# A change to a kernel

A Trainium2 kernel in raw Bass. Each change is traced through the code before it is run; then its result is given, and at the end why.

## The inputs

From the reference program:

~~~python
kernel_name = 'mk_sandwich_d1_jaxref_r8_1482c4'
_drawn_inputs = setup_inputs
def setup_inputs(seed: int=0):
    np.random.seed(seed)
    _w = jnp.asarray
    def _L0_attn_setup():
        import jax, jax.numpy as jnp
        import numpy as np
        B, N, E = (2, 256, 256)
        H, D = (16, 128)
        BASE = 10000.0
        def rope(t, offset=0):
            d = t.shape[-1]
            pos = jnp.arange(t.shape[1], dtype=jnp.float32) + offset
            inv = BASE ** (-jnp.arange(0, d, 2, dtype=jnp.float32) / d)
            ang = pos[:, None] * inv[None, :]
            cos = jnp.cos(ang)[None, :, None, :]
            sin = jnp.sin(ang)[None, :, None, :]
            t1, t2 = (t[..., :d // 2], t[..., d // 2:])
            return jnp.concatenate([t1 * cos - t2 * sin, t2 * cos + t1 * sin], axis=-1)
        key = jax.random.key(seed)
        ks = jax.random.split(key, 6)
        s = lambda k, shape, fan: jax.random.normal(k, shape, jnp.float32) / np.sqrt(fan)
        return {'x': jax.random.normal(ks[0], (B, N, E), jnp.float32), 'Wq': s(ks[1], (H * D, E), E), 'Wkv': s(ks[2], (2 * D, E), E), 'Wkvh': s(ks[3], (2 * H, E), E), 'Wg': s(ks[4], (2 * H, E), E), 'Wout': s(ks[5], (E, H * D), H * D)}
    _L0_attn_in = _L0_attn_setup()
    def _L0_ffn_setup():
        import jax, jax.numpy as jnp
        import numpy as np
        GROUP_SIZE = 64
        def ternary_quant(w_fp32, g=GROUP_SIZE):
            w = w_fp32.astype(jnp.bfloat16)
            w_g = w.reshape(-1, g)
            scale = jnp.clip(jnp.mean(jnp.abs(w_g), axis=-1, keepdims=True), 1e-08, None)
            q = jnp.clip(jnp.round(w_g / scale), -1, 1)
            w_hat = (q * scale).reshape(w.shape)
            return w + jax.lax.stop_gradient(w_hat - w)
        def rms_norm(x):
            eps = jnp.finfo(x.dtype).eps.astype(jnp.float32)
            xf = x.astype(jnp.float32)
            inv = jax.lax.rsqrt(jnp.mean(xf * xf, axis=-1, keepdims=True) + eps)
            return (xf * inv).astype(x.dtype)
        key = jax.random.key(seed)
        k1, k2, k3 = jax.random.split(key, 3)
        B, S, D = (2, 256, 256)
        H = 4 * D
        x = jax.random.normal(k1, (B, S, D), dtype=jnp.float32).astype(jnp.bfloat16)
        w_gate_up = jax.random.normal(k2, (2 * H, D), dtype=jnp.float32) * 0.02
        w_proj = jax.random.normal(k3, (D, H), dtype=jnp.float32) * 0.02
        return {'x': x, 'w_gate_up': w_gate_up, 'w_proj': w_proj}
    _L0_ffn_in = _L0_ffn_setup()
    _d = {'L0_attn_x': _L0_attn_in['x'], 'L0_attn_Wq': _L0_attn_in['Wq'], 'L0_attn_Wkv': _L0_attn_in['Wkv'], 'L0_attn_Wkvh': _L0_attn_in['Wkvh'], 'L0_attn_Wg': _L0_attn_in['Wg'], 'L0_attn_Wout': _L0_attn_in['Wout'], 'L0_ffn_w_gate_up': _L0_ffn_in['w_gate_up'], 'L0_ffn_w_proj': _L0_ffn_in['w_proj']}
    _x0 = _d['L0_attn_x']
    _d['L0_attn_x'] = jax.random.normal(jax.random.fold_in(jax.random.key(seed), 1), (16, 256, 256), dtype=_x0.dtype)
    del _x0
    return _d
def setup_inputs(seed=0):
    import zlib
    import numpy as np
    out = dict(_drawn_inputs(seed))
    spreads = {}
    factors = {}
    for name, (base, spread) in spreads.items():
        noise = np.random.default_rng([zlib.crc32(name.encode()), seed]).standard_normal(out[name].shape)
        drawn = base * np.exp(spread * noise) if base else spread * noise
        out[name] = jnp.asarray(drawn.astype(out[name].dtype))
    for name, factor in factors.items():
        out[name] = (out[name] * factor).astype(out[name].dtype)
    return out
~~~

## The kernel

This version passes the check below. Parts that the changes do not touch are left out, as marked.

~~~python
from contextlib import ExitStack
import numpy as np
import concourse.bass as bass
from concourse import mybir
F32 = mybir.dt.float32
F32R = mybir.dt.float32r
BF16 = mybir.dt.bfloat16
ACT = mybir.ActivationFunctionType
ALU = mybir.AluOpType
AX = mybir.AxisListType
P = 128
BATCH, N, E = 16, 256, 256
H, D = 16, 128
# ... lines 14 to 18 left out
NT = N // P
ET = E // P
TILES = BATCH * NT
HP = 2
# ... lines 23 to 25 left out
MASKED = -1e30
ARENA = 15360
LAG = dict(project=0, cos=0, swap=0, key=0, rope=1, score=1, softmax=2, turn=3, value=4, out=5)
# ... lines 29 to 52 left out
def sandwich_kernel(nc, x, wq, wkv, wkvh, wg, wout, wgu, wproj, rope, out):
    ctx = ExitStack()
    with ctx:
        def sb(name, shape, dt=F32):
            return ctx.enter_context(nc.sbuf_tensor(name, shape, dt))
        def sem(name):
            return ctx.enter_context(nc.semaphore(name))
        X = sb("X", [P, TILES, E])
        wq_hi = sb("wq_hi", [P, ET, H, D], F32R)
        wq_lo = sb("wq_lo", [P, ET, H, D], F32R)
        wkv_hi = sb("wkv_hi", [P, ET, 2 * D], F32R)
        wkv_lo = sb("wkv_lo", [P, ET, 2 * D], F32R)
        whg_hi = sb("whg_hi", [P, ET, P], F32R)
        whg_lo = sb("whg_lo", [P, ET, P], F32R)
        wo_hi = sb("wo_hi", [P, H, E], F32R)
        wo_lo = sb("wo_lo", [P, H, E], F32R)
# ... lines 69 to 78 stand in the diff
        vals_hi = [sb(f"vals_hi{i}", [P, NT, D], F32R) for i in range(2)]
        vals_lo = [sb(f"vals_lo{i}", [P, NT, D], F32R) for i in range(2)]
        vh_col = [sb(f"vh_col{i}", [P, NT, 2 * H]) for i in range(2)]
        o_hi_all = sb("o_hi", [P, 2, HP, N], F32R)
        o_lo_all = sb("o_lo", [P, 2, HP, N], F32R)
        o_hi = [o_hi_all[:, i, :, :] for i in range(2)]
        o_lo = [o_lo_all[:, i, :, :] for i in range(2)]
        spare = sb("spare", [P, 2 * NT * E])
        pt_split = sb("pt_split", [P, 2, 2, 6 * P], F32R)
        pt_hi, pt_lo = ([pt_split[:, j, i, :] for i in range(2)] for j in range(2))
        arena = sb("arena", [P, ARENA])
        used = [0]
        def carve(*shape):
            n = int(np.prod(shape))
            a = arena[:, used[0]:used[0] + n]
            used[0] += n
            assert used[0] <= ARENA
            if len(shape) == 2:
                a = a.rearrange("p (a b) -> p a b", b=shape[1])
            return a
        rope_at = used[0]
        q_rot = [carve(HP, N) for _ in range(2)]
        q_cos = [carve(HP, N) for _ in range(2)]
        q_swap = [carve(HP, N) for _ in range(2)]
        kh_all = [carve(HP, N) for _ in range(4)]
        y_at = used[0]
# ... lines 105 to 111 stand in the diff
        k_cos, k_swap = carve(N), carve(N)
        gate_e = carve(N)
        v_flat = carve(N)
        coef = carve(N)
        carve(N)
        kv_cum = [carve(N) for _ in range(2)]
        small = carve(128)
        w_stage_at = used[0]
        w_stage = carve(FF)
        w_words = [carve(FF // 2) for _ in range(4)]
        w_bf, w_signs, w_other, w_tern = (a.bitcast(BF16) for a in w_words)
        keys_at = used[0]
        keys = [carve(N) for _ in range(2)][::-1]
        carve(N)
        w_small = carve(64)
        small3 = carve(64)
        used[0] = y_at
        stage_kv = carve(2, E)
        stage_hg = carve(E)
# ... lines 131 to 140 left out
        w_final = [carve(FF // 2) for _ in range(CHUNKS)]
# ... lines 142 to 145 left out
        hid = [carve(FT, N) for _ in range(2)]
        x2n = [carve(NT, E) for _ in range(2)]
        assert used[0] <= y_at
        used[0] = T_at
        sig = [carve(FC * N) for _ in range(2)]
        zn = [carve(NT, E) for _ in range(2)]
        assert used[0] <= front_at_word
        used[0] = front_at_word
        squares = [carve(FT, N)]
        used[0] = w_stage_at
        squares.append(carve(FT, N))
        res = [spare[:, i * NT * E:(i + 1) * NT * E].rearrange("p (t e) -> p t e", e=E) for i in range(2)]
        x2_hi, x2_lo = xt_hi, xt_lo
# ... lines 159 to 165 stand in the diff
        ln2_stat = small[:, 66:78].rearrange("p (t a) -> p t a", a=6)
        ln2_agg = small[:, 78:82].rearrange("p (t a) -> p t a", a=2)
        ln2_rstd = small[:, 82:84]
        gate_mark = small[:, 84:86]
        ln1_minus, ln2_minus = small[:, 90:92], small[:, 92:94]
        ln1_bias, ln2_bias = small[:, 86:88], small[:, 88:90]
# ... lines 172 to 183 left out
        kh_dram = nc.dram_tensor("kh_rows", [BATCH, H, N], F32, kind="Internal").ap()
        psum = ctx.enter_context(nc.psum_tensor("psum", [P, 8, 512], F32))
        bank = [psum[:, i, :] for i in range(8)]
        Q_BANK, O_BANK, Y_BANK, F_BANK = bank[0], bank[5], bank[6], bank[7]
# ... lines 188 to 193 stand in the diff
        x_first, x_second, x_half, x_rest = (sem(f"x_{k}") for k in ("first", "second", "half", "rest"))
        w_in = {k: sem(f"w_in_{k}") for k in ("q0", "q1", "kv", "hg", "o")}
        w_turned, w_hi_done, w_lo_done = sem("w_turned"), sem("w_hi_done"), sem("w_lo_done")
        ln1_stats, ln1_aggr, ln1_eps, ln1_inv, ln1_biased, ln1_done = (
            sem(f"ln1_{k}") for k in ("stats", "aggr", "eps", "inv", "biased", "done"))
        xt_turned, xt_hi_done, xt_lo_done = sem("xt_turned"), sem("xt_hi_done"), sem("xt_lo_done")
        kg_ready, k_swapped, k_cos_done, k_sin_done, k_ready = (
            sem(k) for k in ("kg_ready", "k_swapped", "k_cos_done", "k_sin_done", "k_ready"))
        gate_exp, gate_one, decay_done, coef_done, kvw_done, cum_done = (
            sem(k) for k in ("gate_exp", "gate_one", "decay_done", "coef_done", "kvw_done", "cum_done"))
        v_ready, v_hi_done, v_lo_done, vh_turned, vh_copied = (
            sem(k) for k in ("v_ready", "v_hi_done", "v_lo_done", "vh_turned", "vh_copied"))
        v_made, v_taken = sem("v_made"), sem("v_taken")
        kh_stored, kh_spread = sem("kh_stored"), sem("kh_spread")
        y_copied, ln2_stats, ln2_aggr, ln2_eps, ln2_inv, ln2_biased = (
            sem(k) for k in ("y_copied", "ln2_stats", "ln2_aggr", "ln2_eps", "ln2_inv", "ln2_biased"))
        ln2_done, x1_done = sem("ln2_done"), sem("x1_done")
        ln1_neg, ln2_neg = sem("ln1_neg"), sem("ln2_neg")
        last_lo_done = sem("last_lo_done")
        q_ready, q_swapped, q_cosined, q_sined, q_roped = (
# ... lines 214 to 221 stand in the diff
        wt_cast, wt_summed, wt_scaled, wt_above, wt_compared, wt_decided, wt_signed, wt_changed, wt_done, wt_turned, wt_copied = (
            sem(f"wt_{k}") for k in ("cast", "summed", "scaled", "above", "compared", "decided", "signed", "changed", "done",
                                     "turned", "copied"))
        wgu_placed, wpr_placed = sem("wgu_placed"), sem("wpr_placed")
        x2_stats, x2_aggr, x2_eps, x2_neg, x2_inv, x2_biased, x2_norm, x2_turned, x2_hi_done, x2_lo_done = (
            sem(f"x2_{k}") for k in ("stats", "aggr", "eps", "neg", "inv", "biased", "norm", "turned", "hi_done",
                                     "lo_done"))
        gate_ready, up_ready, gate_silu, h_ready, h_squared, ht_hi_done, ht_lo_done = (
            sem(k) for k in ("gate_ready", "up_ready", "gate_silu", "h_ready", "h_squared", "ht_hi_done", "ht_lo_done"))
        h_added, h_summed, sum_ready, z_floored, z_ready = (
            sem(k) for k in ("h_added", "h_summed", "sum_ready", "z_floored", "z_ready"))
        z_stats, z_aggr, z_eps, z_neg, z_inv, z_biased, z_norm, res_done = (
            sem(k) for k in ("z_stats", "z_aggr", "z_eps", "z_neg", "z_inv", "z_biased", "z_norm", "res_done"))
        tile_done = sem("tile_done")
        stored = [sem(f"stored{i}") for i in range(2)]
        block = ctx.enter_context(nc.Block())
        def at_least(eng, s, value):
            if not (isinstance(value, int) and value <= 0):
                eng.wait_ge(s, value)
        def pair_at(g0, s, lag):
            g = g0 + (s - lag)
            if isinstance(g0, int) and not 0 <= g < STEPS:
                return None
            return g, (s - lag) % PAIRS, s < lag
# ... lines 246 to 258 left out
        def head_count(g, j):
            return g * HP + (j + 1)
# ... lines 261 to 305 left out
        last_turn = {b: max(i for i, other in enumerate(turn_banks) if other == b) + 1 for b in turn_banks}
# ... lines 307 to 327 left out
        def _(sp):
            tile_rows = x.rearrange("b (t p) e -> p (b t) e", p=P)
            half = TILES // 2
            sp.dma_start(X[:, 0:NT, :], tile_rows[:, 0:NT, :]).then_inc(x_first, 16)
            sp.dma_start(stage_kv, wkv.rearrange("(t p) e -> p t e", p=P)).then_inc(w_in["kv"], 16)
            sp.dma_start(stage_hg[0:2 * H, :], wkvh).then_inc(w_in["hg"], 16)
            sp.dma_start(stage_hg[2 * H:4 * H, :], wg).then_inc(w_in["hg"], 16)
            q_rows = wq.rearrange("(t p) e -> p t e", p=P)
            sp.dma_start(stage_q0, q_rows[:, 0:QF, :]).then_inc(w_in["q0"], 16)
            sp.dma_start(tables[:, :, :], rope).then_inc(tables_in, 16)
            sp.dma_start(X[:, NT:2 * NT, :], tile_rows[:, NT:2 * NT, :]).then_inc(x_second, 16)
            sp.dma_start(stage_q1, q_rows[:, QF:H, :]).then_inc(w_in["q1"], 16)
            sp.dma_start(stage_o, wout.rearrange("(t p) c -> p t c", p=P)).then_inc(w_in["o"], 16)
# ... lines 341 to 344 left out
            def address(value):
                return value if isinstance(value, int) else sp.snap(value)
            def store_kh(c0, par):
                row = kh_flat[bass.ds(address(c0 * (H * N // PAIRS)), H * N)]
                sp.wait_ge(cum_done, c0 + PAIRS)
                sp.dma_start(row.rearrange("(h n) -> h n", n=N), kv_cum[par][0:H, :]).then_inc(kh_stored, 16)
            def spread_kh(g0, p):
                g = g0 + p
                if isinstance(g, int) and not g < STEPS:
                    return
                row = kh_flat[bass.ds(address(g * (H * N // PAIRS)), HP * N)]
                at_least(sp, k_scaled, g - 3)
                if p % PAIRS == 0:
                    sp.wait_ge(kh_stored, g * (16 // PAIRS) + 16)
                elif is_first(g, -1):
# ... lines 360 to 365 stand in the diff
                        sp.wait_ge(wt_in, 16 + 16 * CHUNKS)
                        sp.wait_ge(wt_stored, 16 + 16 * CHUNKS)
                        for c in range(CHUNKS):
                            sp.dma_start(w_final[c], tern_dram[c]).then_inc(wt_back, 16)
                    c0 = front_at(g0, s, "store")
                    if c0 is not None:
# ... lines 372 to 377 stand in the diff
                        if c < CHUNKS - ET:
                            o = o.rearrange("p (t e) -> p t e", e=E)
                        sp.dma_start(o, i_).then_inc(wt_rows, 16)
                    if isinstance(g0, int) and g0 == 0 and s == PAIRS - 1:
                        sp.wait_ge(w_turned, len(turns))
                        sp.dma_start(w_stage.rearrange("p (t e) -> p t e", e=E), gu_rows[0]).then_inc(wt_in, 16)
                        sp.dma_start(X[:, half:TILES, :], tile_rows[:, half:TILES, :]).then_inc(x_rest, 16)
                    c0 = chunk_at(g0, s, "next_load")
                    if c0 is not None:
                        rows = rows_flat[bass.ds(address(c0 * (P * FF // ROUND) + P * FF // 2), P * FF)]
                        sp.wait_ge(wt_rows, 16 * CHUNKS)
                        sp.dma_start(w_stage, rows.rearrange("(p f) -> p f", f=FF)).then_inc(wt_in, 16)
                    c0 = chunk_at(g0, s, "store_chunk")
                    if c0 is not None:
                        rows = tern_flat[bass.ds(address(c0 * (P * FF // 2 // ROUND) - P * FF // 4), P * FF // 2)]
                        sp.wait_ge(wt_copied, chunks_done(c0) + ROUND)
                        sp.dma_start(rows.rearrange("(p f) -> p f", f=FF // 2), w_turned_bf).then_inc(wt_stored, 16)
# ... lines 395 to 397 left out
            sp.dma_start(X[:, 2 * NT:half, :], tile_rows[:, 2 * NT:half, :]).then_inc(x_half, 16)
            over_batches(sp, batch)
            out_rows = out.rearrange("b (t p) e -> p (b t) e", p=P)
            with sp.Fori(0, BATCH - 3, 2) as u:
                for i in range(2):
                    rows = out_rows[:, bass.ds(address((u + i) * NT), NT), :]
                    sp.wait_ge(res_done, u + i + 1)
                    sp.dma_start(rows, res[i]).then_inc(stored[i], 16)
            sp.wait_ge(res_done, BATCH - 1)
            sp.dma_start(out_rows[:, TILES - 2 * NT:TILES - NT, :], res[0]).then_inc(stored[0], 16)
            for t in range(NT):
                sp.wait_ge(*((tile_done, t + 1) if t < NT - 1 else (res_done, BATCH)))
                sp.dma_start(out_rows[:, TILES - NT + t, :], res[1][:, t, :]).then_inc(stored[1], 16)
            sp.wait_ge(stored[0], 16 * BATCH // 2)
            sp.wait_ge(stored[1], 16 * BATCH // 2 + 16)
        @block.gpsimd
        def _(pool):
            nc.gpsimd.memset(minus_half[:, :], -0.5).then_inc(zeroed, 1)
            nc.gpsimd.memset(ident[:, :], 0.0).then_inc(zeroed, 1)
            nc.gpsimd.memset(ident_bf[:, :], 0.0).then_inc(zeroed, 1)
            nc.gpsimd.memset(eps[:, :], LN_EPS).then_inc(zeroed, 1)
            nc.gpsimd.memset(mask[:, :], 0.0).then_inc(zeroed, 1)
            nc.gpsimd.memset(minus_one, -1.0).then_inc(zeroed, 1)
            pool.wait_ge(zeroed, 6)
            for m in (ident, ident_bf):
# ... lines 423 to 430 stand in the diff
                nc.gpsimd.tensor_tensor(ln1_rstd, ln1_agg[:, :, 1], eps[:, 0:1].to_broadcast([P, NT]), ALU.add)\
                    .then_inc(ln1_eps, PAIRS)
                nc.gpsimd.tensor_tensor(ln1_minus, ln1_agg[:, :, 0], minus_one, ALU.mult).then_inc(ln1_neg, PAIRS)
                pool.wait_ge(ln1_eps, c0 + PAIRS)
# ... lines 435 to 437 left out
                nc.gpsimd.tensor_tensor(ln1_bias, ln1_minus, ln1_rstd, ALU.mult).then_inc(ln1_biased, PAIRS)
            def key_sin(c0):
                pool.wait_ge(k_swapped, c0 + PAIRS)
                nc.gpsimd.tensor_tensor(k_swap, k_swap, sink, ALU.mult).then_inc(k_sin_done, PAIRS)
# ... lines 442 to 446 left out
            def invert_y(c0):
                pool.wait_ge(ln2_aggr, c0 + PAIRS)
                nc.gpsimd.tensor_tensor(ln2_rstd, ln2_agg[:, :, 1], eps[:, 0:1].to_broadcast([P, NT]), ALU.add)\
                    .then_inc(ln2_eps, PAIRS)
                nc.gpsimd.tensor_tensor(ln2_minus, ln2_agg[:, :, 0], minus_one, ALU.mult).then_inc(ln2_neg, PAIRS)
# ... lines 452 to 455 left out
                nc.gpsimd.tensor_tensor(ln2_bias, ln2_minus, ln2_rstd, ALU.mult).then_inc(ln2_biased, PAIRS)
# ... lines 457 to 460 left out
            def queries_sin(g0, s):
                at = pair_at(g0, s, LAG["rope"])
                if at:
                    g, p, _ = at
                    swap, spread = q_swap[p % 2], sinq.unsqueeze(1).to_broadcast([P, HP, N])
                    pool.wait_ge(q_swapped, g + 1)
                    nc.gpsimd.tensor_tensor(swap, swap, spread, ALU.mult).then_inc(q_sined, 1)
            def queries_add(g0, s):
                at = pair_at(g0, s, LAG["rope"])
                if at:
                    g, p, _ = at
                    pool.wait_ge(q_sined, g + 1)
                    pool.wait_ge(q_cosined, g + 1)
                    at_least(pool, s_ready, (g - 2) * HP + HP)
                    nc.gpsimd.tensor_tensor(q_rot[p % 2], q_cos[p % 2], q_swap[p % 2], ALU.add).then_inc(q_roped, 1)
            def scale_keys(g0, par, s):
                at = pair_at(g0, s, LAG["key"])
                if at:
                    g, p, _ = at
# ... lines 480 to 482 left out
                    at_least(pool, s_ready, (g - 2) * HP + HP)
                    if is_first(g0, g - 1):
                        pool.wait_ge(k_scaled, 1)
                    nc.gpsimd.tensor_tensor(k_head[p % 2], keys[par].unsqueeze(1).to_broadcast([P, HP, N]), kh_all[p % 4],
                                            ALU.mult).then_inc(k_scaled, 1)
            def normalise(g0, s):
# ... lines 489 to 498 stand in the diff
                    pool.wait_ge(wt_summed, chunks_done(c0))
                    nc.gpsimd.tensor_scalar(w_scale, w_sums, 1.0 / GROUP, 1e-8, ALU.mult, ALU.max).then_inc(wt_scaled, ROUND)
                    nc.gpsimd.tensor_scalar(w_half, w_sums, 0.5 / GROUP, 0.5e-8, ALU.mult, ALU.max)\
                        .then_inc(wt_scaled, ROUND)
                    nc.gpsimd.tensor_scalar(w_below, w_sums, -0.5 / GROUP, -0.5e-8, ALU.mult, ALU.min)\
# ... lines 504 to 509 left out
            def invert_x2(u):
                pool.wait_ge(x2_aggr, u * 2 * NT + 2 * NT)
                at_least(pool, x2_norm, u * NT)
                nc.gpsimd.tensor_tensor(x2_rstd, x2_agg[:, :, 1], eps[:, :].to_broadcast([P, NT]), ALU.add)\
                    .then_inc(x2_eps, 1)
                nc.gpsimd.tensor_tensor(x2_minus, x2_agg[:, :, 0], minus_one, ALU.mult).then_inc(x2_neg, 1)
# ... lines 516 to 519 left out
                nc.gpsimd.tensor_tensor(x2_bias, x2_minus, x2_rstd, ALU.mult).then_inc(x2_biased, 1)
            def invert_z(u, i):
# ... lines 522 to 525 left out
                nc.gpsimd.tensor_tensor(z_minus, z_agg[:, :, 0], minus_one, ALU.mult).then_inc(z_neg, 1)
# ... lines 527 to 530 left out
                nc.gpsimd.tensor_tensor(z_bias, z_minus, z_rstd, ALU.mult).then_inc(z_biased, 1)
# ... lines 532 to 613 left out
        def _(pe):
# ... lines 615 to 623 left out
            def turn_weight(i):
                what, _, _, b, left = turns[i]
# ... lines 626 to 630 left out
                if kind == "kv":
                    blocks = [(b[:, (k * 2 + t) * P:(k * 2 + t + 1) * P], stage_kv[:, t, k * P:(k + 1) * P])
                              for k in range(ET) for t in range(2)]
                elif kind == "hg":
                    blocks = [(b[:, k * 4 * H:(k + 1) * 4 * H], stage_hg[0:4 * H, k * P:(k + 1) * P]) for k in range(ET)]
                elif kind == "q":
                    stage, first = (stage_q0, what[1]) if what[1] < QF else (stage_q1, what[1] - QF)
                    blocks = [(b[:, (k * 2 + j) * P:(k * 2 + j + 1) * P], stage[:, first + j, k * P:(k + 1) * P])
                              for k in range(ET) for j in range(2)]
                else:
                    blocks = [(b[:, (j * ET + t) * P:(j * ET + t + 1) * P],
# ... lines 642 to 671 left out
            def first_keys():
                halves = ((F_BANK[:, 0:N], wkv_hi, wkv_lo, slice(0, D)), (F_BANK[:, N:2 * N], whg_hi, whg_lo, slice(0, P)))
                pe.wait_ge(w_lo_done, 2)
# ... lines 675 to 721 left out
            def project(g0, par, s):
                at = pair_at(g0, s, LAG["project"])
                if at:
                    g, p, _ = at
                    if p == 0:
                        pe.wait_ge(xt_lo_done, g0 + PAIRS)
                    if g0 == 0:
                        pe.wait_ge(w_lo_done, 3 + p)
# ... lines 730 to 736 left out
            def score(g0, par, s):
                at = pair_at(g0, s, LAG["score"])
                if at:
                    g, p, _ = at
                    q, kt = q_rot[p % 2], k_head[p % 2]
                    pe.wait_ge(q_roped, g + 1)
                    pe.wait_ge(k_scaled, g + 1)
                    if is_first(g0, g):
                        pe.wait_ge(v_lo_done, PAIRS)
# ... lines 746 to 752 stand in the diff
            def turn(g0, par, s):
# ... lines 754 to 769 stand in the diff
                    g, p, back = at
                    vh, vl, ph, pl = vals_hi[par ^ back], vals_lo[par ^ back], pt_hi[p % 2], pt_lo[p % 2]
                    pe.wait_ge(pt_lo_done, head_count(g, HP - 1))
                    if p == 0:
                        pe.wait_ge(v_lo_done, (g0 - PAIRS if back else g0) + PAIRS)
                    if isinstance(g0, int) and g == 0:
                        pe.wait_ge(w_lo_done, last_turn[5])
# ... lines 777 to 779 left out
                    three_passes(heads(O_BANK, N)[:, :, P:N], [(vh[:, 1, :], vl[:, 1, :], ph[:, second], pl[:, second])],
                                 start=False, skip=True).then_inc(o_ready, 1)
            def project_out(g0, par, s):
                at = pair_at(g0, s, LAG["out"])
                if at:
# ... lines 785 to 788 left out
                    if isinstance(g0, int) and g < H // HP:
                        pe.wait_ge(w_lo_done, len(turns))
# ... lines 791 to 808 left out
            def up(u, i, c):
                if c == 0:
                    pe.wait_ge(x2_lo_done, u + 1)
                if u == 0 and c == 0:
                    pe.wait_ge(q_swapped, STEPS)
                    pe.wait_ge(s_max, STEPS * HP)
# ... lines 815 to 885 left out
            def batch(g0, par, steps):
                for s in range(steps):
# ... lines 888 to 916 left out
                    c0 = front_at(g0, s, "turn")
# ... lines 918 to 922 left out
                    c0 = front_at(g0, s, "made")
# ... lines 924 to 927 left out
                        turn_values(c0, 1 - par)
                    if first_unit_at(g0, s, "turn"):
                        turn_x2(0, 0)
                    project_out(g0, par, s)
# ... lines 932 to 938 stand in the diff
            turn_weight(1)
            keep_busy(F_BANK, 3)
            turn_x(0, 0)
            turn_weight(2)
# ... lines 943 to 946 left out
        def _(act):
            def weight_hi(i):
                what, hi, _, b, _ = turns[i]
# ... lines 950 to 952 left out
            def norm_x(c0, tiles):
# ... lines 954 to 956 left out
                for t in tiles:
                    nc.scalar.activation(xn[:, t, :], xs[:, t, :], ACT.Identity, bias=ln1_bias[:, t:t + 1],
                                         scale=ln1_rstd[:, t:t + 1]).then_inc(ln1_done, PAIRS // NT)
            def norm_y(c0, tiles):
                act.wait_ge(ln2_biased, c0 + PAIRS)
                act.wait_ge(x1_done, c0 + PAIRS)
                for t in tiles:
                    nc.scalar.activation(y_norm[:, t, :], y_sb[:, t, :], ACT.Identity, bias=ln2_bias[:, t:t + 1],
                                         scale=ln2_rstd[:, t:t + 1]).then_inc(ln2_done, PAIRS // NT)
# ... lines 966 to 993 left out
            def swap(g0, s):
                at = pair_at(g0, s, LAG["swap"])
                if at:
                    g, p, _ = at
# ... lines 998 to 1001 left out
                    nc.scalar.activation(flat[0:half, :], Q_BANK[half:D, :], ACT.Copy)
                    nc.scalar.activation(flat[half:D, :], Q_BANK[0:half, :], ACT.Copy).then_inc(q_swapped, 1)
            def exponent(g0, s):
# ... lines 1005 to 1017 stand in the diff
                at = pair_at(g0, s, LAG["turn"])
                if at:
                    g, p, back = at
                    vh = vh_col[par ^ back]
                    at_least(act, o_ready, g - 1)
                    if p == 0:
# ... lines 1024 to 1030 stand in the diff
            def split_o(g0, s):
                at = pair_at(g0, s, LAG["value"])
                if at:
                    g, p, _ = at
# ... lines 1035 to 1048 left out
            def first_silu(g0, s):
                if isinstance(g0, int) and g0 + s == STEPS + 1:
# ... lines 1051 to 1065 left out
            def norm_x2(u, i, tiles=range(NT)):
# ... lines 1067 to 1070 left out
                for t in tiles:
                    nc.scalar.activation(x2_rows(u, i)[:, t, :], x_batch(u)[:, t, :], ACT.Identity, bias=x2_bias[:, t:t + 1],
                                         scale=x2_rstd[:, t:t + 1]).then_inc(x2_norm, 1)
            def norm_z(u, i):
                act.wait_ge(z_biased, u + 1)
                at_least(act, res_done, u - 1)
                for t in range(NT):
                    nc.scalar.activation(zn[i][:, t, :], Z_BANK[i][:, t * E:(t + 1) * E], ACT.Identity, bias=z_bias[:, t:t + 1],
                                         scale=z_rstd[:, t:t + 1]).then_inc(z_norm, 1)
# ... lines 1080 to 1179 left out
        def _(dve):
            nc.vector.memset(whg_hi[:, :, 4 * H:P].bitcast(F32), 0.0).then_inc(ln2_done, PAIRS)
            nc.vector.memset(whg_lo[:, :, 4 * H:P].bitcast(F32), 0.0).then_inc(x1_done, PAIRS)
            nc.vector.memset(small[:, 94:96], 0.0).then_inc(kh_in[0], 16)
            nc.vector.memset(ones[:, :], 1.0).then_inc(wt_copied, ROUND)
            nc.vector.memset(gate_mark, 0.0).then_inc(wt_stored, 16)
            def weight_lo(i):
                what, hi, lo, b, _ = turns[i]
                o, view = turn_target(what, lo)
                dve.wait_ge(w_hi_done, i + 1)
                nc.vector.tensor_tensor(o, view(bank[b]), turn_target(what, hi)[0].bitcast(F32), ALU.subtract)\
                    .then_inc(w_lo_done, 1)
# ... lines 1192 to 1209 left out
            def keys_cos(c0):
# ... lines 1211 to 1213 left out
                nc.vector.tensor_tensor(k_cos, F_BANK[:, 0:N], cosk, ALU.mult).then_inc(k_cos_done, PAIRS)
# ... lines 1215 to 1221 left out
            def decays(c0, half):
                tokens = slice(half * P, (half + 1) * P)
                dve.wait_ge(gate_one, c0 + PAIRS)
                if half == 0:
                    if c0 == 0:
                        dve.wait_ge(w_lo_done, 2)
                    else:
                        dve.wait_ge(k_swapped, c0 + PAIRS)
                nc.vector.reciprocal(decay_rows(c0)[:, tokens], gate_e[rows, tokens]).then_inc(decay_done, PAIRS // 2)
            def coefs(c0):
                dve.wait_ge(decay_done, c0 + PAIRS)
                nc.vector.tensor_tensor_scan(coef[rows, :], ones[2 * H:4 * H, :].to_broadcast([2 * H, N]),
                                             decay_rows(c0), 1.0, ALU.mult, ALU.mult).then_inc(coef_done, PAIRS)
# ... lines 1235 to 1265 left out
            def scale_first():
                dve.wait_ge(kh_spread, 1)
                dve.wait_ge(k_ready, PAIRS)
                nc.vector.tensor_tensor(k_head[0], keys[0].unsqueeze(1).to_broadcast([P, HP, N]), heads(S_BANK[0], N), ALU.mult)\
                    .then_inc(k_scaled, 1)
            def queries_cos(g0, s):
                at = pair_at(g0, s, LAG["cos"])
                if at:
                    g, p, _ = at
                    dve.wait_ge(q_ready, g + 1)
                    at_least(dve, q_roped, g - 1)
                    nc.vector.tensor_tensor(q_cos[p % 2], heads(Q_BANK, N), cosq.unsqueeze(1).to_broadcast([P, HP, N]),
                                            ALU.mult).then_inc(q_cosined, 1)
            def maxima(g0, s, j):
# ... lines 1280 to 1293 stand in the diff
                at = pair_at(g0, s, LAG["softmax"])
# ... lines 1295 to 1302 stand in the diff
                    g, p, back = at
                    vh, h, b = vh_col[par ^ back], H + p * HP + j, PT_BANK[j]
                    dve.wait_ge(pt_hi_done, head_count(g, j))
                    at_least(dve, o_ready, g - 1)
                    for t, (o, i) in enumerate(((slice(j * N, (j + 1) * N), slice(0, N)),
                                                (slice(HP * N + j * P, HP * N + (j + 1) * P), slice(N, N + P)))):
                        last = nc.vector.scalar_tensor_tensor(pt_lo[p % 2][:, o], b[:, i], vh[:, t, h:h + 1],
                                                              pt_hi[p % 2][:, o].bitcast(F32), ALU.mult, ALU.subtract)
                    last.then_inc(pt_lo_done, 1)
            def split_o(g0, s):
                at = pair_at(g0, s, LAG["value"])
                if at:
                    g, p, _ = at
# ... lines 1316 to 1369 left out
            def multiply(u, i, c):
# ... lines 1371 to 1375 left out
                nc.vector.tensor_tensor(hid[i][:, tiles, :].rearrange("p f n -> p (f n)"), sig[c % 2], bank[c % 2 * 2 + 1],
                                        ALU.mult).then_inc(h_ready, 1)
# ... lines 1378 to 1463 left out
            def batch(g0, par, steps):
                if isinstance(g0, int) and g0 == 0:
                    dve.wait_ge(x_second, 16)
                for s in range(steps):
# ... lines 1468 to 1487 left out
                    c0 = tail_at(g0, s, "stats")
                    if c0 is not None:
                        stats_y(c0)
                        gather_y(c0)
# ... lines 1492 to 1497 stand in the diff
                    for t, stage in enumerate(("stats_a", "stats_b")):
                        c0 = front_at(g0, s, stage)
                        if c0 is not None:
                            stats_x(c0, (t,))
# ... lines 1502 to 1586 left out
~~~

## The check

Each version is built for the chip and then run in the instruction-level simulator with its race detector on. The run must end, and the outputs must be finite and agree with the reference within bounds. A version can fail by a data race, a semaphore race, a deadlock, NaN or inf, wrong values, a read of memory that it has not written, or a refusal by the build. The simulator fills memory that was never written with NaN and refuses most reads of bytes that still belong to an earlier tile. The race detector takes semaphore waits and drains, with what follows from them, as order. Queue order serves between TensorE's matmuls and transposes, except in the row-tile case below; on another engine it does not order a compute instruction's write after an earlier compute instruction's read, whatever the distance. It also counts as data races, when nothing orders them, two engines on one PSUM bank and 32-partition quadrant, reads included; two matmuls from different row tiles of one tiling mode into one bank and quadrant; and two Pool instructions in which different Q7 cores both read or both write the same 16 partitions, the cores being counted from each operand's start partition. A wait on an engine's compute instruction covers its earlier compute instructions. Most reads of SBUF or PSUM bytes last written under another tensor's name are refused, padding included.

## Change 1, to the kernel above

~~~diff
--- before.py
+++ after.py
@@ -69,10 +69,12 @@
         tables = sb("tables", [P, 4, N])
         ident = sb("ident", [P, P])
         ident_bf = sb("ident_bf", [P, P], BF16)
-        mask = sb("mask", [P, HP * P])
+        mask = sb("mask", [P, 3 * P])
         ones = sb("ones", [P, 1])
         minus_half = sb("minus_half", [P, NT])
         eps = sb("eps", [P, 1])
+        blocks = sb("blocks", [P, 4 * P])
+        inverses = sb("inverses", [P, 64])
         cosq, sinq, cosk, sink = (tables[:, i, :] for i in range(4))
         xt_hi = [sb(f"xt_hi{i}", [P, ET, N], F32R) for i in range(2)]
         xt_lo = [sb(f"xt_lo{i}", [P, ET, N], F32R) for i in range(2)]
@@ -105,7 +107,7 @@
         y_sb = carve(NT, E)
         y_norm = carve(NT, E)
         T_at = used[0]
-        T = [carve(HP, 3 * P) for _ in range(2)]
+        T = [carve(HP * 3 * P) for _ in range(2)]
         k_head = [carve(HP, N) for _ in range(2)]
         front_at_word = used[0]
         xn = carve(NT, E)
@@ -159,7 +161,7 @@
         ht_hi, ht_lo = ([w[:, i * FT:(i + 1) * FT, :] for i in range(2)] for w in (wo_hi, wo_lo))
         nmax = [small[:, 4 * i:4 * i + 4] for i in range(4)]
         rsum = [small[:, 16 + 4 * i:20 + 4 * i] for i in range(4)]
-        rinv = [small[:, 96 + 8 * i:104 + 8 * i] for i in range(4)]
+        rinv = [inverses[:, 16 * i:16 * i + 16] for i in range(4)]
         ln1_stat = small[:, 48:60].rearrange("p (t a) -> p t a", a=6)
         ln1_agg = small[:, 60:64].rearrange("p (t a) -> p t a", a=2)
         ln1_rstd = small[:, 64:66]
@@ -188,6 +190,8 @@
         S_BANK, PT_BANK = bank[1:3], bank[3:5]
         Z_BANK = [bank[4], bank[6]]
         heads = lambda ap, n: ap.rearrange("p (h n) -> p h n", n=n)
+        T_rows = lambda p, j: T[p % 2][:, 0:4 * P].rearrange("p (b j r) -> p b j r", j=HP, r=P // 2)[:, :, j, :]
+        T_early = lambda p, j: T[p % 2][:, (4 + j) * P:(5 + j) * P]
         consts = sem("consts")
         zeroed = sem("zeroed")
         tables_in = sem("tables_in")
@@ -214,8 +218,8 @@
             sem(k) for k in ("q_ready", "q_swapped", "q_cosined", "q_sined", "q_roped"))
         kh_in = [sem(f"kh_in{i}") for i in range(4)]
         k_scaled = sem("k_scaled")
-        s_ready, s_max, p_exp, p_inv, p_ready = (
-            sem(k) for k in ("s_ready", "s_max", "p_exp", "p_inv", "p_ready"))
+        s_ready, s_max, p_exp, p_inv, p_ready, p_exchanged, pt_filled = (
+            sem(k) for k in ("s_ready", "s_max", "p_exp", "p_inv", "p_ready", "p_exchanged", "pt_filled"))
         pt_ready, pt_hi_done, pt_lo_done, o_ready, o_hi_done, o_lo_done, y_added = (
             sem(k) for k in ("pt_ready", "pt_hi_done", "pt_lo_done", "o_ready", "o_hi_done", "o_lo_done", "y_added"))
         wt_rows, wt_in, wt_stored, wt_back = (sem(f"wt_{k}") for k in ("rows", "in", "stored", "back"))
@@ -360,6 +364,16 @@
                     sp.wait_ge(kh_stored, 16)
                 sp.dma_start(kh_all[p % 4], row.rearrange("(h n) -> h n", n=N).partition_broadcast(P))\
                   .then_inc(kh_in[p % 4], 16)
+            def exchange(g0, s):
+                at = pair_at(g0, s, LAG["softmax"])
+                if at:
+                    g, p, _ = at
+                    sp.wait_ge(p_ready, g + 1)
+                    at_least(sp, pt_filled, (g - 1) * HP + HP)
+                    for b in range(4):
+                        sp.dma_start(blocks[b * 32:(b + 1) * 32, :].rearrange("q (a e) -> q a e", e=P),
+                                     T[p % 2][:, b * P:(b + 1) * P])\
+                          .then_inc(p_exchanged, 16)
             def batch(g0, par, steps):
                 for s in range(steps):
                     if isinstance(g0, int) and g0 == STEPS - PAIRS and s == 0:
@@ -372,6 +386,7 @@
                         store_kh(c0, 1 - par)
                     if not is_first(g0, s) and not is_first(g0, s - 1):
                         spread_kh(g0, s + KH_LEAD)
+                    exchange(g0, s)
                     if isinstance(g0, int) and g0 == 0 and s >= ROWS_STEP and s < ROWS_STEP + CHUNKS:
                         c = min(1 + s - ROWS_STEP, CHUNKS - 1)
                         o, i_ = rows_dram[1 + s - ROWS_STEP], pr_rows[c - (CHUNKS - ET)] if c >= CHUNKS - ET else gu_rows[c]
@@ -423,8 +438,10 @@
                 nc.gpsimd.affine_select(out=m[:, :], in_=m[:, :], compare_op=ALU.not_equal, fill=1.0, base=0,
                                         pattern=[[-1, P]], channel_multiplier=1).then_inc(consts, 1)
             masked_fill = pool.to_reg(MASKED)
-            nc.gpsimd.affine_select(out=mask[:, P:2 * P], in_=mask[:, P:2 * P], compare_op=ALU.is_ge, fill=masked_fill, base=0,
-                                    pattern=[[-1, P]], channel_multiplier=1).then_inc(consts, 1)
+            late_mask = mask[:, 0:2 * P].rearrange("p (b m c) -> p b m c", b=4, m=NT)[:, :, 1, :]
+            for m, pattern in ((late_mask, [[-32, 4], [-1, 32]]), (mask[:, 2 * P:3 * P], [[-1, P]])):
+                nc.gpsimd.affine_select(out=m, in_=m, compare_op=ALU.is_ge, fill=masked_fill, base=0, pattern=pattern,
+                                        channel_multiplier=1).then_inc(consts, 1)
             def invert_x(c0):
                 pool.wait_ge(ln1_aggr, c0 + PAIRS)
                 at_least(pool, ln1_done, c0)
@@ -489,10 +506,10 @@
                 at = pair_at(g0, s, LAG["softmax"])
                 if at:
                     g, p, _ = at
-                    tb = T[p % 2].rearrange("p j (c m) -> p j c m", m=P)
-                    r = rinv[p % 4].rearrange("p (j c) -> p j c", j=HP)[:, :, 0:3]
+                    tb = heads(T[p % 2], P // 2)
                     pool.wait_ge(p_inv, g + 1)
-                    nc.gpsimd.tensor_tensor(tb, tb, r.unsqueeze(3).to_broadcast([P, HP, 3, P]), ALU.mult).then_inc(p_ready, 1)
+                    nc.gpsimd.tensor_tensor(tb, tb, rinv[p % 4][:, 0:12].unsqueeze(2).to_broadcast([P, 12, P // 2]), ALU.mult)\
+                        .then_inc(p_ready, 1)
             def weights_scale(g0, s):
                 c0 = chunk_at(g0, s, "scale")
                 if c0 is not None:
@@ -746,7 +763,8 @@
                     for j in range(HP):
                         sj = S_BANK[j]
                         at_least(pe, s_max, head_count(g - 1, j))
-                        nc.tensor.matmul(sj[:, 0:2 * P], q[:, j, P:N], kt[:, j, :], start=True, stop=True,
+                        by_blocks = kt[:, j, :].rearrange("p (m b c) -> p b m c", m=NT, b=4)
+                        nc.tensor.matmul(sj[:, 0:2 * P], q[:, j, P:N], by_blocks, start=True, stop=True,
                                          skip_group_check=True)
                         nc.tensor.matmul(sj[:, 2 * P:3 * P], q[:, j, 0:P], kt[:, j, 0:P], start=False, stop=True,
                                          skip_group_check=True).then_inc(s_ready, 1)
@@ -754,16 +772,12 @@
                 at = pair_at(g0, s, LAG["turn"])
                 if at:
                     g, p, _ = at
-                    tb = T[p % 2]
                     if isinstance(g0, int) and g == 0:
                         pe.wait_ge(w_lo_done, max(last_turn[3], last_turn[4]))
                     pe.wait_ge(p_ready, g + 1)
                     for j in range(HP):
-                        b = PT_BANK[j]
                         at_least(pe, pt_lo_done, head_count(g - 1, j))
-                        nc.tensor.transpose(b[:, 0:P], tb[:, j, 2 * P:3 * P], ident[:, :])
-                        nc.tensor.transpose(b[:, P:2 * P], tb[:, j, 0:P], ident[:, :])
-                        nc.tensor.transpose(b[:, 2 * P:3 * P], tb[:, j, P:2 * P], ident[:, :]).then_inc(pt_ready, 1)
+                        nc.tensor.transpose(PT_BANK[j][:, 0:P], T_early(p, j), ident[:, :]).then_inc(pt_ready, 1)
             def value(g0, par, s):
                 at = pair_at(g0, s, LAG["value"])
                 if at:
@@ -932,7 +946,7 @@
                     if first_unit_at(g0, s, "up"):
                         up(0, 0, 0)
                     early_unit_step(g0, s, step)
-            pe.wait_ge(consts, 3)
+            pe.wait_ge(consts, 2)
             keep_busy(F_BANK, 9)
             turn_weight(0)
             keep_busy(F_BANK, 2)
@@ -1005,13 +1019,13 @@
                 at = pair_at(g0, s, LAG["softmax"])
                 if at:
                     g, p, _ = at
-                    tb = T[p % 2]
                     at_least(act, p_inv, g - 3)
                     for j in range(HP):
+                        late, early = T_rows(p, j), T_early(p, j)
                         act.wait_ge(s_max, head_count(g, j))
-                        nc.scalar.activation(tb[:, j, 0:2 * P], tb[:, j, 0:2 * P], ACT.Exp, scale=-1.0,
+                        nc.scalar.activation(late, late, ACT.Exp, scale=-1.0,
                                              bias=nmax[p % 4][:, 2 * j:2 * j + 1], accum_out=rsum[p % 4][:, 2 * j:2 * j + 1])
-                        nc.scalar.activation(tb[:, j, 2 * P:3 * P], tb[:, j, 2 * P:3 * P], ACT.Exp, scale=-1.0,
+                        nc.scalar.activation(early, early, ACT.Exp, scale=-1.0,
                                              bias=nmax[p % 4][:, 2 * j + 1:2 * j + 2],
                                              accum_out=rsum[p % 4][:, 2 * j + 1:2 * j + 2]).then_inc(p_exp, 1)
             def split_pt(g0, par, s):
@@ -1024,7 +1038,7 @@
                         act.wait_ge(vh_copied, (g0 - PAIRS if back else g0) + PAIRS)
                     for j in range(HP):
                         h, b = H + p * HP + j, PT_BANK[j]
-                        act.wait_ge(pt_ready, head_count(g, j))
+                        act.wait_ge(pt_filled, head_count(g, j))
                         nc.scalar.activation(pt_hi[p % 2][:, j * N:(j + 1) * N], b[:, 0:N], ACT.Copy, scale=vh[:, 0, h:h + 1])
                         nc.scalar.activation(pt_hi[p % 2][:, HP * N + j * P:HP * N + (j + 1) * P], b[:, N:N + P], ACT.Copy,
                                              scale=vh[:, 1, h:h + 1]).then_inc(pt_hi_done, 1)
@@ -1280,14 +1294,16 @@
                 at = pair_at(g0, s, LAG["score"])
                 if at:
                     g, p, _ = at
-                    tb = T[p % 2]
                     if j == 0:
                         at_least(dve, pt_ready, (g - 2) * HP + HP)
+                        at_least(dve, p_exchanged, (g - 2) * 64 + 64)
                     dve.wait_ge(s_ready, head_count(g, j))
+                    if isinstance(g0, int) and g == 0 and j == 0:
+                        dve.wait_ge(consts, 4)
                     nc.vector.memset(gate_mark[:, j:j + 1], 0.0)
-                    nc.vector.tensor_tensor_reduce(tb[:, j, 0:2 * P], S_BANK[j][:, 0:2 * P], mask[:, :], -1.0, -MASKED,
+                    nc.vector.tensor_tensor_reduce(T_rows(p, j), S_BANK[j][:, 0:2 * P], mask[:, 0:2 * P], -1.0, -MASKED,
                                                    ALU.add, ALU.min, nmax[p % 4][:, 2 * j:2 * j + 1])
-                    nc.vector.tensor_tensor_reduce(tb[:, j, 2 * P:3 * P], S_BANK[j][:, 2 * P:3 * P], mask[:, P:2 * P], -1.0,
+                    nc.vector.tensor_tensor_reduce(T_early(p, j), S_BANK[j][:, 2 * P:3 * P], mask[:, 2 * P:3 * P], -1.0,
                                                    -MASKED, ALU.add, ALU.min, nmax[p % 4][:, 2 * j + 1:2 * j + 2])\
                         .then_inc(s_max, 1)
             def invert_sums(g0, s):
@@ -1295,8 +1311,21 @@
                 if at:
                     g, p, _ = at
                     dve.wait_ge(p_exp, head_count(g, HP - 1))
-                    nc.vector.reciprocal(heads(rinv[p % 4], 2), rsum[p % 4].unsqueeze(2).to_broadcast([P, 2 * HP, 2]))\
-                        .then_inc(p_inv, 1)
+                    sums, made = rsum[p % 4].rearrange("p (j t) -> p t j", t=NT), rinv[p % 4]
+                    nc.vector.reciprocal(made[:, 0:8].rearrange("p (b j) -> p b j", j=HP),
+                                         sums[:, 0, :].unsqueeze(1).to_broadcast([P, 4, HP]))
+                    nc.vector.reciprocal(made[:, 8:12].rearrange("p (j h) -> p j h", j=HP),
+                                         sums[:, 1, :].unsqueeze(2).to_broadcast([P, HP, 2])).then_inc(p_inv, 1)
+            def fill_pt(g0, s):
+                at = pair_at(g0, s, LAG["turn"])
+                if at:
+                    g, p, _ = at
+                    dve.wait_ge(p_exchanged, g * 64 + 64)
+                    for j in range(HP):
+                        dve.wait_ge(pt_ready, head_count(g, j))
+                        nc.vector.transpose(PT_BANK[j][:, P:3 * P].rearrange("p (m q a) -> p m a q", m=NT, a=4),
+                                            blocks[:, :].rearrange("p (a j m c) -> p j m a c", j=HP, m=NT, c=32)[:, j])\
+                          .then_inc(pt_filled, 1)
             def split_pt(g0, par, s, j):
                 at = pair_at(g0, s, LAG["turn"])
                 if at:
@@ -1492,6 +1521,7 @@
                     if is_first(g0, s - 2) or is_first(g0, s - 3):
                         queries_cos(g0, s)
                     invert_sums(g0, s)
+                    fill_pt(g0, s)
                     c0 = front_at(g0, s, "gates_one")
                     if c0 is not None:
                         gates_one(c0)
~~~

### Trace

1. Hunks in order.
   - Tensors: `mask` grows to 3P; `blocks` [P,4P] and `inverses` [P,64] are new.
   - `T` becomes flat, 768 words, two buffers. `rinv` moves to `inverses`, 16 words each.
   - `T_rows` and `T_early` are views of `T`. New semaphores: `p_exchanged`, `pt_filled`.
   - SP: `exchange`, four DMAs T→`blocks`, called after `spread_kh`.
   - Pool: two mask selects, so `consts` ends at 4; `normalise` uses 12 factors.
   - PE: score columns are reordered, one transpose per head remains, and the start wait is `consts` 2.
   - ACT: exp goes over the new views; `split_pt` waits on `pt_filled`.
   - DVE: `maxima` has new waits and views; two reciprocals; `fill_pt` transposes `blocks` into PT_BANK (banks 3, 4).

2. Space. Visible bytes per partition:
   - X 32768; wq pair 32768; wkv 4096; whg 2048; wo 32768: 104448.
   - tables 4096, ident 512, ident_bf 256, mask 1536: 110848.
   - blocks 2048, inverses 256: 113152. xt 8192: 121344. vals 4096, vh_col 512: 125952.
   - o 8192, spare 4096, pt_split 12288: 150528. arena 61440: 211968.
   - ones, minus_half and eps add 16, or 96 if padded to 32 each: at most 212064.

   The Trainium skill's SBUF page gives about 208 KiB, so about 800 bytes remain. Any further `sb` in left-out lines is unseen. The carves keep the same word count, since `HP*3*P` = 768 as before. It fits on what is printed.

3. Does the score permutation agree with the mask? `by_blocks` is "p (m b c) -> p b m c", so score column b*64+m*32+c holds key m*128+b*32+c. The late mask view `[:, :, 1, :]` is [P,4,32] with value s-32b-c ≥ 0: for m=1, key 128+32b+c against query 128+s. Correct; m=0 stays 0 from the memset of all of `mask`. The early mask, 2P:3P, is the old triangle. `T_rows` puts column b*64+r at word b*128+j*64+r, in the same order. Early words are 512+128j. Both heads tile 0:768 exactly.

4. Does the exchange plus transpose give P transposed? The DMA source is row s, words b*128+e, e=j*64+m*32+c. The destination "q a e" in flat order has s=4q+a, so blocks[b*32+q, a*128+e] = T[4q+a, b*128+e]. `fill_pt` reads (m,a,c) blocks for head j; 32x32 transposes stay inside quadrant b and give out[b*32+c, (m,a,q)], stored at P+m*128+4q+a = P+m*128+s. So partition b*32+c holds key m*128+b*32+c at query column s. The old code had keys 0..127 at P:2P and 128..255 at 2P:3P: the same. Values are right.

5. Operand legality. The blocks view steps partitions in dim 0 only; `a` steps 128 words inside the row. The DMA sides are [32,4,128] and [128,128], equal in elements but not in shape. The 4-byte PSUM write by VectorE is allowed by the PSUM page. The transpose tables list SBUF as the DVE transpose's destination; the Trainium skill does not say that PSUM is refused. The transpose operands are both [P,2,4,32], within three free dims. `T_rows` [P,4,64] beside the [P,256] score and mask slices also agrees only in count. The builder's shape rule is not printed, so this stays a residual risk.

6. Sums. `rsum` words 2j are late and 2j+1 early; "p (j t) -> p t j" makes `sums[:,0,:]` late. made[b*2+j] takes late j, matching T's 64-word block b*2+j. made[8+2j+h] takes early j, matching T block 8+2j+h. `normalise` reads only 0:12, all written. `p_inv` on the second reciprocal covers the first.

7. Constants. Pool increments `consts` for ident, ident_bf, late mask and early mask: 4. PE needs only the first two, hence 2. Mask readers formerly inherited PE's wait of 3; is that lost? `dve.wait_ge(consts, 4)` stands before the first reduce at g=0, j=0. It closes.

8. Exchange semaphore. At g=0, SP waits `p_ready` 1 and skips the zero wait. The DMAs bring 64; `fill_pt` waits 64. At g=1, SP waits `pt_filled` 2, then brings 128. At g=127 it waits 254 and brings 8192. Can increments of g mix with the count of g-1? The g DMAs issue only after `pt_filled` 2g, and that fill waited on `p_exchanged` 64g. `maxima` for g waits 64(g-1); exchange g-1 cannot start until that count has been met. The full-count rule of the DMA page holds.

9. Buffer reuse.
   - T[0], g=2: `maxima` waits `pt_ready` 2 (PE's read of the early part) and `p_exchanged` 64 (the DMA read). ACT and Pool accesses come before `p_ready`.
   - `blocks`: overwritten only after both heads' `pt_filled`.
   - PT_BANK[j]: PE writes 0:P after `pt_lo_done` of g-1; DVE fills after `pt_ready`; ACT reads after `pt_filled`; DVE's residual reads after `pt_hi_done`; PE's next write waits on `pt_lo_done`. No two engines overlap in a bank. The DVE write of g after the DVE read of g-1 is ordered through `pt_lo_done`, PE and `pt_ready`.

10. Deadlock over a step. At step s, SP's exchange (pair s-2) needs exp, reciprocals and `normalise` of step s, and the fill of pair s-3, also step s. That fill needs the exchange issued at SP step s-1 and PE's turn of step s. DVE's `maxima` at s (pair s-1) needs the exchange of s-3, also from SP step s-1. No cycle there. `spread_kh` precedes the exchange, so key loads keep their lead.
   One new tie: ACT's `split_pt` at s waits on a fill that sits behind `invert_sums`, which waits on ACT's `exponent` at s. It would close a cycle only if `split_pt` preceded `exponent`; ACT's step order is left out. The chunk stage tables are left out too.

11. Drain. `sig` overlays `T_at`. The first silu into `sig` runs at step STEPS+1 = 129, when pair 126 in T[0] is at its turn. ACT's `split_pt` of 126 waits `pt_filled`, which implies the exchange has ended, so a silu issued behind it is safe. The silu's own waits and position are left out. The second chunk over T[1] has the same dependence on pair 127.

12. Name clash: `blocks` is also assigned inside `turn_weight`, where it is a function local; the outer tensor is untouched there.

13. Weighing. Layout, mask, factors, counts and reuse all close. The remaining risks are shape strictness for the DMA and reduce, the narrow space margin, and unseen ACT order in the steps and drain. The riskiest new access is the DMA read of `T` against the next `maxima` write, closed by `at_least(dve, p_exchanged, (g - 2) * 64 + 64)`. The forecast is a pass.

Verdict before the run: it passes the check (chance of passing: 72 in 100).

### Result

The version passed the check. It also gave the right result on a Trainium2 chip.

## Why change 1 passed

A near version failed with a data race:

~~~text
PsumBankConflict: PSUM bank conflict (core 0): DVE WRITE(psum) and the earlier PE WRITE(psum) both use PSUM bank 3, partitions 0-31, and nothing orders them: the earlier instruction is PE instruction #168 and engine DVE is only synchronized with PE instructions through #167.
Prior Instruction I-3763 :  PE Matmult wait:S[p_ready]>=1 out=[dt.float32@psum_set+1536:[[4096, 128], [1, 128]]] in=[dt.float32@ident_set:[[128, 128], [1, 128]], dt.float32@arena_set+6656:[[15360, 128], [1, 128]]] start_tensor_calc=True stop_tensor_calc=True is_transpose=True tile_size=(128, 128) tile_position=(0, 0)  update:S[pt_ready]++1
[cut]
~~~

From that version to this one:

~~~diff
--- before.py
+++ after.py
@@ -947,5 +947,5 @@
                         up(0, 0, 0)
                     early_unit_step(g0, s, step)
-            pe.wait_ge(consts, 4)
+            pe.wait_ge(consts, 2)
             keep_busy(F_BANK, 9)
             turn_weight(0)
@@ -1039,5 +1039,4 @@
                     for j in range(HP):
                         h, b = H + p * HP + j, PT_BANK[j]
-                        act.wait_ge(pt_ready, head_count(g, j))
                         act.wait_ge(pt_filled, head_count(g, j))
                         nc.scalar.activation(pt_hi[p % 2][:, j * N:(j + 1) * N], b[:, 0:N], ACT.Copy, scale=vh[:, 0, h:h + 1])
@@ -1300,8 +1299,10 @@
                         at_least(dve, p_exchanged, (g - 2) * 64 + 64)
                     dve.wait_ge(s_ready, head_count(g, j))
+                    if isinstance(g0, int) and g == 0 and j == 0:
+                        dve.wait_ge(consts, 4)
                     nc.vector.memset(gate_mark[:, j:j + 1], 0.0)
                     nc.vector.tensor_tensor_reduce(T_rows(p, j), S_BANK[j][:, 0:2 * P], mask[:, 0:2 * P], -1.0, -MASKED,
                                                    ALU.add, ALU.min, nmax[p % 4][:, 2 * j:2 * j + 1])
-                    nc.vector.tensor_tensor_reduce(T_early(p, j), S_BANK[j][:, 2 * P:3 * P], mask[:, P:2 * P], -1.0,
+                    nc.vector.tensor_tensor_reduce(T_early(p, j), S_BANK[j][:, 2 * P:3 * P], mask[:, 2 * P:3 * P], -1.0,
                                                    -MASKED, ALU.add, ALU.min, nmax[p % 4][:, 2 * j + 1:2 * j + 2])\
                         .then_inc(s_max, 1)
@@ -1320,8 +1321,7 @@
                 if at:
                     g, p, _ = at
-                    if isinstance(g0, int) and g == 0:
-                        dve.wait_ge(w_lo_done, max(last_turn[3], last_turn[4]))
                     dve.wait_ge(p_exchanged, g * 64 + 64)
                     for j in range(HP):
+                        dve.wait_ge(pt_ready, head_count(g, j))
                         nc.vector.transpose(PT_BANK[j][:, P:3 * P].rearrange("p (m q a) -> p m a q", m=NT, a=4),
                                             blocks[:, :].rearrange("p (a j m c) -> p j m a c", j=HP, m=NT, c=32)[:, j])\
~~~

The easiest place to break is PT_BANK, which now has two writers. PE's `nc.tensor.transpose(PT_BANK[j][:, 0:P], T_early(p, j), ident[:, :])` and DVE's `nc.vector.transpose` into columns P:3P use different words of one bank. The deciding rule, in the check's text and the PSUM skill page, is that two engines on one bank and quadrant need an order even at disjoint columns.

`p_exchanged` gives none against PE: both the exchange and the PE transpose start from `p_ready`, so they are siblings. `dve.wait_ge(pt_ready, head_count(g, j))`, inside the head loop, orders the fill after PE. ACT's `pt_filled` wait then covers both writers, so its own `pt_ready` wait could go.

In the near version that wait stood in ACT's `split_pt`, while `fill_pt` had `p_exchanged` and a first-trip `w_lo_done` wait. Its message names bank 3, which is `PT_BANK[0]`. The PE transpose waits `S[p_ready]>=1` and increments `pt_ready`, and DVE is synchronized only through #167, one short of #168. The DVE instruction is not printed; it is likely the first `fill_pt` transpose. The last hunk supplies that order.

The trace in hindsight. The forecast was right. Step 9 decided it with "DVE fills after `pt_ready`", although step 13 named the DMA read of `T` against the next `maxima` write as the riskiest new access.

Step 11, "The second chunk over T[1]": `multiply` pairs `sig` with a 512-word bank, so `sig[1]` takes words 512 to 1024 from `T_at`. T[0] ends at word 768; the chunk therefore covers T[0]'s last 256 words and T[1]'s first 256.

The pass settles the shape doubts of step 5, the narrow margin of step 2 and the ACT order of step 10 for build and simulator; the chip run gave the right result too. Steps 2, 10 and 11 rested partly on left-out lines.

To carry over. When part of a PSUM bank's filling moves from PE to DVE, check that waits or drains, with what follows from them, order the new writer after PE's write to that bank and quadrant, even at disjoint columns; a sibling chain from the same source, or a wait in the later reader, does not order the two writers.
